# A change to a kernel

A Trainium2 kernel in raw Bass. Each change is traced through the code before it is run; then its result is given, and at the end why.

## The inputs

From the reference program:

~~~python
kernel_name = 'mk_xattn_seq_d1_seqx_r8_1d617c'
~~~

The reference program's inputs, by name, type and shape:

~~~text
x: float32 [64, 64, 256]
ctx_2048: float32 [64, 64, 256]
L0_xattn_ln1_w: float32 [256]
L0_xattn_ln1_b: float32 [256]
L0_xattn_ln2_w: float32 [256]
L0_xattn_ln2_b: float32 [256]
L0_xattn_maa_x: float32 [256]
L0_xattn_maa_w1: float32 [256, 160]
L0_xattn_maa_w2: float32 [5, 32, 256]
L0_xattn_maa_stack: float32 [5, 256]
L0_xattn_time_decay: float32 [256]
L0_xattn_decay_w1: float32 [256, 64]
L0_xattn_decay_w2: float32 [64, 256]
L0_xattn_faaaa: float32 [32, 8]
L0_xattn_Wr: float32 [256, 256]
L0_xattn_Wk: float32 [256, 256]
L0_xattn_Wv: float32 [256, 256]
L0_xattn_Wg: float32 [256, 256]
L0_xattn_Wo: float32 [256, 256]
L0_xattn_gn_w: float32 [256]
L0_xattn_gn_b: float32 [256]
L0_xattn_ffn_maa_k: float32 [256]
L0_xattn_ffn_maa_r: float32 [256]
L0_xattn_ffn_Wk: float32 [256, 256]
L0_xattn_ffn_Wr: float32 [256, 256]
L0_xattn_ffn_Wv: float32 [256, 256]
~~~

## The kernel

This version passes the check below. Parts that the changes do not touch are left out, as marked.

~~~python
from contextlib import ExitStack
import concourse.bass as bass
from concourse import mybir
F32 = mybir.dt.float32
ALU = mybir.AluOpType
ACT = mybir.ActivationFunctionType
B, L, E, H = 64, 64, 256, 32
S = E // H
LORA, DECAY = 32, 64
EPS = 1e-5
ROOT = 16
assert ROOT * ROOT == E
P = 128
FOLD, DFOLD = P // LORA, P // DECAY
HF = E // P
SEQS = [4, 6, 8, 8, 8, 8, 8, 8, 6]
FIRST = [sum(SEQS[:c]) for c in range(len(SEQS))]
NCH = len(SEQS)
NB = 8
T = NB * L
TT = T // P
assert sum(SEQS) == B and all(2 <= n <= NB and n * L % P == 0 for n in SEQS)
G4 = P // H
JH = S // G4
NQ = JH * HF
DVE_ORDER = [("a3", 3), ("mix4", 2), ("sc2", 3), ("sc3", 3), ("rs2", 3), ("rs3", 3), ("rk", 2), ("out", 4),
             ("att", 3), ("a0", 2), ("bonus", 2), ("cen", 3), ("shift", 1), ("sc0", 2), ("a1", 2), ("gate", 3),
             ("rs0", 2), ("mix0", 1), ("res", 3), ("mix1", 1), ("sc1", 2), ("mix2", 1), ("rs1", 2), ("a2", 2),
             ("mix3", 1), ("shift2", 3)]
PE_ORDER = [("P4", 2), ("W1", 1), ("X01", 1), ("WO", 3), ("S0", 2), ("X2", 1), ("P0", 1), ("X3", 1), ("S1", 2),
            ("T2", 3), ("P1", 1), ("X4", 1), ("RR", 3), ("D1", 1), ("KK", 3), ("D2", 1), ("P3", 1), ("Y2", 3),
            ("S2", 2), ("S3", 2), ("CB", 1), ("T1", 0), ("M", 2), ("VR", 2)]
ACT_ORDER = [("w", 2), ("r", 2), ("nrm", 1), ("xn", 1), ("sq", 3), ("rstd", 3), ("tg", 2), ("th", 1),
             ("st", 0), ("st2", 3), ("v", 1), ("nrm2", 3), ("xn2", 3), ("k", 1), ("rr", 3), ("thd", 1),
             ("kk", 3)]
POOL_ORDER = [("rd2", 4), ("s03", 3), ("ad3", 2), ("ad4", 2), ("rd1", 1), ("ad0", 1), ("s00", 2), ("ay", 4),
              ("s01", 2), ("s02", 2), ("ad1", 1)]
SP_ORDER = [("lx", 2), ("vst", 3), ("sx2", 5), ("vl0", 3), ("vl1", 3), ("lr", 4)]
LAGS = 5
ADDED = (0, 1, 3, 4)
MIXED = {0: 1, 1: 2, 3: 4, 4: 5}
FILL = 2
BY_DMA = (1, 3, 4)
VECS = ["ln1_w", "ln1_b", "ln2_w", "ln2_b", "maa_x", "maa0", "maa1", "maa2", "maa3", "maa4",
        "time_decay", "u", "gn_w", "gn_b", "ffn_k", "ffn_r"]
COL = {name: HF * n for n, name in enumerate(VECS)}
MIX_K, MIX_W, MIX_V, MIX_R, MIX_G = range(5)
MIXES = [MIX_V, MIX_K, MIX_W, MIX_R, MIX_G]
LARGE = ["Wv", "Wk", "Wr", "Wg", "Wo", "Fr", "Fk", "Fv"]
def extent(c):
    return SEQS[c], SEQS[c] * L, SEQS[c] * L // P
def build(nc, x, prev, s0, vecs, w1, w2, dw1, dw2, large, consts, out):
    vscr = nc.dram_tensor("v_scratch", [2, E * T], F32, kind="Internal").ap()
    with ExitStack() as ctx:
        def sb(name, shape):
            return ctx.enter_context(nc.sbuf_tensor(name, shape, F32))
        def sem(name):
            return ctx.enter_context(nc.semaphore(name))
        prev_sb = sb("prev_sb", [P, 2, HF, B])
        s0_sb = sb("s0_sb", [P, HF, S, B])
        vec_sb = sb("vec_sb", [P, HF * len(VECS)])
        w1_sb = sb("w1_sb", [P, HF, 5 * LORA])
        w2_sb, w24_sb = sb("w2_sb", [P, E]), sb("w24_sb", [P, FOLD, E])
        dw1_sb = sb("dw1_sb", [P, HF, DECAY])
        dw2_sb = sb("dw2_sb", [P, DFOLD, E])
        large_sb = sb("large_sb", [P, len(LARGE), HF, E])
        const_sb = sb("const_sb", [P, 2 * P + HF * P + HF * H])
        eps_sb = sb("eps_sb", [P, 1])
        eps_row = sb("eps_row", [P, 1])
        neg_half = sb("neg_half", [P, TT])
        ident = const_sb[:, 0:P]
        head_mean = const_sb[:, P:2 * P]
        sum_u_wide = const_sb[:, 2 * P:2 * P + HF * P].rearrange("p (a m) -> p a m", a=HF)
        sum_k = const_sb[:, 2 * P + HF * P:].rearrange("p (a m) -> p a m", a=HF)
        x_tok = sb("x_tok", [P, 2, TT, E])
        mean1 = sb("mean1", [P, TT])
        var1 = sb("var1", [P, TT])
        rs1 = sb("rs1", [P, TT])
        sh1 = sb("sh1", [P, TT])
        xhat = sb("xhat", [P, TT, E])
        xn = sb("xn", [P, 2, HF, T])
        sx = sb("sx", [P, HF, T])
        mix = sb("mix", [P, HF, T])
        th = sb("th", [P, 2, T])
        x5 = sb("x5", [P, 4, HF, T])
        v_sb = sb("v_sb", [P, JH, T])
        k_sb = sb("k_sb", [P, 2, HF, T])
        r_sb = sb("r_sb", [P, 2, HF, T])
        w_sb = sb("w_sb", [P, 2, HF, NB, L])
        thd = sb("thd", [P, T // DFOLD])
        sg = sb("sg", [P, 2, JH, T])
        bonus = sb("bonus", [P, 2, JH, T])
        vrep = sb("vrep", [P, HF, S * T])
        kv = sb("kv", [P, 2, G4, NB, L])
        att = sb("att", [P, JH, T])
        sq = sb("sq", [P, JH, T])
        rstd = sb("rstd", [P, T])
        xres = sb("xres", [P, TT, E])
        mean2 = sb("mean2", [P, TT])
        var2 = sb("var2", [P, TT])
        rs2 = sb("rs2", [P, TT])
        sh2 = sb("sh2", [P, TT])
        xn2 = sb("xn2", [P, HF, T])
        xk = sb("xk", [P, HF, T])
        xr = sb("xr", [P, HF, T])
        trr = sb("trr", [P, TT, E])
        ob = sb("ob", [P, TT, E])
        pa = ctx.enter_context(nc.psum_tensor("pa", [P, 2, T], F32))
        pb = ctx.enter_context(nc.psum_tensor("pb", [P, 2, T], F32))
        pc = ctx.enter_context(nc.psum_tensor("pc", [P, 2, T], F32))
        patt = ctx.enter_context(nc.psum_tensor("patt", [P, JH, T], F32))
        pc_tok = pc[:, :, :].rearrange("p a (t e) -> p (a t) e", e=E)
        in_const, in_vec, in_prev, in_w1, in_w2, in_dw, in_s0 = [
            sem(n) for n in ("in_const", "in_vec", "in_prev", "in_w1", "in_w2", "in_dw", "in_s0")]
        in_vk, in_rg, in_late = [sem(n) for n in ("in_vk", "in_rg", "in_late")]
        LARGE_PARTS = [(["Wv", "Wk"], in_vk), (["Wr", "Wg"], in_rg), (["Wo", "Fv"], in_late)]
        x_in = [sem("x_in0"), sem("x_in1")]
        res_in, v_stored, v_in, out_stored = sem("res_in"), sem("v_stored"), sem("v_in"), sem("out_stored")
        inited, s0_put = sem("inited"), sem("s0_put")
        scale1_ready, shift1_ready, scale2_ready, shift2_ready = [sem(n) for n in ("scale1_ready", "shift1_ready", "scale2_ready", "shift2_ready")]
        mean1_ready, var1_ready, xhat_ready, sx_ready, mix_ready = [sem(n) for n in ("mean1_ready", "var1_ready", "xhat_ready", "sx_ready", "mix_ready")]
        mixed, rk_ready, bonus_ready, sg_ready = [sem(n) for n in ("mixed", "rk_ready", "bonus_ready", "sg_ready")]
        x5_ready = {n: sem(f"x5_ready{n}") for n in ADDED}
        x5_added = {n: sem(f"x5_added{n}") for n in ADDED}
        kv_ready, state_ready, rs_ready = [sem(n) for n in ("kv_ready", "state_ready", "rs_ready")]
        att_ready, cen_ready, scaled, y_ready, x2_ready = [sem(n) for n in ("att_ready", "cen_ready", "scaled", "y_ready", "x2_ready")]
        mean2_ready, var2_ready, xhat2_ready, sx2_ready, xk_ready, xr_ready = [sem(n) for n in ("mean2_ready", "var2_ready", "xhat2_ready", "sx2_ready", "xk_ready", "xr_ready")]
        gated, out_ready, u_put, fv_put, ln_put = [sem(n) for n in ("gated", "out_ready", "u_put", "fv_put", "ln_put")]
        x2_stored, y_added, squared1, squared2 = [sem(n) for n in ("x2_stored", "y_added", "squared1", "squared2")]
        xn_ready, th_ready, v_ready, k_ready, thd_ready, r_ready = [sem(n) for n in ("xn_ready", "th_ready", "v_ready", "k_ready", "thd_ready", "r_ready")]
        e_ready, w_ready, sq_ready, ln_ready, rstd_ready = [sem(n) for n in ("e_ready", "w_ready", "sq_ready", "ln_ready", "rstd_ready")]
        xn2_ready, trr_ready, relu_ready, kk_ready = [sem(n) for n in ("xn2_ready", "trr_ready", "relu_ready", "kk_ready")]
        t1_done, w1_done, x_done, pv_done, pk_done, d1_done, pr_done, d2_done, pg_done, cb_done = [
            sem(n) for n in ("t1_done", "w1_done", "x_done", "pv_done", "pk_done", "d1_done", "pr_done", "d2_done", "pg_done", "cb_done")]
        summed, mean_done, var_done, wo_done, t2_done, rr_done, kk_done, y2_done = [
            sem(n) for n in ("summed", "mean_done", "var_done", "wo_done", "t2_done", "rr_done", "kk_done", "y2_done")]
        rk, kk_buf, xhat2, sx2, e_buf = th, sq, ob, sq, mix
        def vec(name, half):
            return vec_sb[:, COL[name] + half:COL[name] + half + 1]
        def weight(name, kt):
            return large_sb[:, LARGE.index(name), kt, :]
        def whole(name):
            return large_sb[:, LARGE.index(name)].rearrange("p a e -> p (a e)")
        def by_seq(ap):
            return ap.rearrange("p (b t) -> p b t", t=L)
        v_in_half = [v_in, sem("v_in1")]
        def x5_slot(n):
            return n % 4
        def dma_adds(c, n):
            return c >= FILL and n in BY_DMA
        def wait_x5(engine, c, n):
            if dma_adds(c, n):
                engine.wait_ge(x5_added[n], 16 * (c + 1 - FILL))
            else:
                engine.wait_ge(x5_ready[n], min(c + 1, FILL) if n in BY_DMA else c + 1)
        def tokens(dram, c):
            n = extent(c)[1]
            return dram[FIRST[c] * L:FIRST[c] * L + n, :].rearrange("(t p) e -> p t e", p=P)
        block = ctx.enter_context(nc.Block())
        @block.sync
        def _(sp):
            def scratch(c, p):
                n = extent(c)[1]
                return vscr[p, 0:E * n].rearrange("(h d t) -> h d t", h=H, d=S)
            def load_x(c, p):
                if c >= 2:
                    sp.wait_ge(xhat_ready, c - 1)
                sp.dma_start(x_tok[:, p, 0:extent(c)[2]], tokens(x, c)).then_inc(x_in[p], 16)
            def load_large(names, done):
                lo, hi = LARGE.index(names[0]), LARGE.index(names[-1]) + 1
                sp.dma_start(large_sb[:, lo:hi, :, :], large[:, lo:hi]).then_inc(done, 16)
            def load_next(c, p):
                if c >= 2:
                    load_x(c, p)
            def store_v(c, p):
                sp.wait_ge(v_ready, c + 1)
                for j in range(JH):
                    sp.dma_start(scratch(c, p)[:, G4 * j:G4 * (j + 1), :].rearrange("h d t -> d h t"),
                                 v_sb[:, j, 0:extent(c)[1]]).then_inc(v_stored, 16)
            def load_v(c, p, half):
                if half == 0:
                    sp.wait_ge(v_stored, 16 * JH * (c + 1))
                if c >= 1:
                    sp.wait_ge(kv_ready, NQ * (c - 1) + (NQ - 1 if half == 0 else NQ))
                heads = H // HF
                n = extent(c)[1]
                src = scratch(c, p).rearrange("h d t -> h (d t)")[half * heads:(half + 1) * heads]
                src = src.unsqueeze(1).broadcast_to([heads, S, S * n])
                sp.dma_start(vrep[:, half, 0:S * n], src).then_inc(v_in_half[half], 16)
            def load_res(c, p):
                if c >= 1:
                    sp.wait_ge(x2_stored, 16 * c)
                    sp.wait_ge(xhat2_ready, c)
                sp.dma_start(xres[:, 0:extent(c)[2], :], tokens(x, c)).then_inc(res_in, 16)
            def store_x2(c, p):
                if c < NCH - 1:
                    sp.wait_ge(x2_ready, c + 1)
                    sp.dma_start(tokens(out, c), xres[:, 0:extent(c)[2], :]).then_inc(x2_stored, 16)
                    return
                sp.wait_ge(out_ready, 1)
                sp.dma_start(tokens(out, c), ob[:, 0:extent(c)[2], :]).then_inc(out_stored, 16)
            load_x(0, 0)
            sp.dma_start(const_sb[:, :], consts).then_inc(in_const, 16)
            sp.dma_start(vec_sb[:, :], vecs).then_inc(in_vec, 16)
            sp.dma_start(prev_sb[:, :, :, :], prev).then_inc(in_prev, 16)
            sp.dma_start(w1_sb[:, :, :], w1).then_inc(in_w1, 16)
            sp.dma_start(w2_sb[:, :], w2[:, 0]).then_inc(in_w2, 16)
# ... lines 208 to 228 left out
        def _(pool):
            pool.memset(w_sb[:, :, :, :, 0:1], 0.0).then_inc(inited, 1)
            pool.memset(eps_sb[:, :], EPS).then_inc(inited, 1)
            pool.memset(eps_row[:, :], E * EPS).then_inc(inited, 1)
            pool.memset(neg_half[:, :], -0.5).then_inc(inited, 1)
            pool.wait_ge(inited, 4)
            def add_xn(c, n):
                if not dma_adds(c, n):
                    return
                pool.wait_ge(mixed, 5 * c + MIXED[n])
                nt = extent(c)[1]
                pool.dma_start(x5[:, x5_slot(n), :, 0:nt], xn[:, c % 2, :, 0:nt], accum_op=ALU.add).then_inc(x5_added[n], 16)
            def token_scale(c, var, rs, done, var_ready, used):
                pool.wait_ge(var_ready, c + 1)
                if c >= 1:
                    pool.wait_ge(used, c)
                n = extent(c)[2]
                pool.tensor_tensor(rs[:, 0:n], var[:, 0:n], neg_half[:, 0:n], ALU.pow).then_inc(done, 1)
            def put_s0(c, q):
                j, half = divmod(q, HF)
                if c > 0 or q >= 2:
                    pool.wait_ge(summed, NQ * c + q - 1)
                if c == 0 and q == 0:
                    pool.wait_ge(in_s0, 16)
                nb = extent(c)[0]
                pool.tensor_copy(kv[:, q % 2, :, 0:nb, 0],
                                 s0_sb[:, half, G4 * j:G4 * (j + 1), FIRST[c]:FIRST[c] + nb]).then_inc(s0_put, 1)
            def add_y(c):
                if c == NCH - 1:
                    return
                pool.wait_ge(gated, c + 1)
                pool.wait_ge(x2_stored, 16 * (c + 1))
                pool.dma_start(tokens(out, c), trr[:, 0:extent(c)[2], :], accum_op=ALU.add).then_inc(y_added, 16)
            stages = {
                "ay": add_y, **{f"ad{n}": (lambda c, n=n: add_xn(c, n)) for n in ADDED},
# ... lines 264 to 271 left out
        def _(dve):
            def a_shift(c, p):
# ... lines 274 to 276 left out
                if c == 0:
                    dve.wait_ge(in_prev, 16)
                dve.tensor_tensor(seqs[0][:, :, :, 0], prev_sb[:, 1, :, FIRST[c]:FIRST[c] + nb], seqs[1][:, :, :, 0], ALU.subtract)
                dve.tensor_tensor(seqs[0][:, :, :, 1:L], seqs[1][:, :, :, 0:L - 1], seqs[1][:, :, :, 1:L], ALU.subtract).then_inc(sx_ready, 1)
                dve.wait_ge(sx_ready, c + 1)
                if c >= 1:
# ... lines 283 to 288 left out
            def mix_half(c, n, a, src):
                g, nt = MIXES[n], extent(c)[1]
                return dve.scalar_tensor_tensor(out=x5[:, x5_slot(n), a, 0:nt], in0=src[:, 0:nt], scalar=vec(f"maa{g}", a),
                                                in1=sx[:, a, 0:nt], op0=ALU.add, op1=ALU.mult)
            def add_xn(c, n):
                nt = extent(c)[1]
                if not dma_adds(c, n):
                    dve.wait_ge(mixed, 5 * c + MIXED[n])
                    dst = x5[:, x5_slot(n), :, 0:nt]
                    dve.tensor_tensor(dst, dst, xn[:, c % 2, :, 0:nt], ALU.add).then_inc(x5_ready[n], 1)
            def a_mix(c, p, n):
                dve.wait_ge(x_done, 4 * c + (4 if n == 4 else 1))
                if n == 4:
                    dve.wait_ge(pv_done, c + 1)
                elif c >= 1:
                    dve.wait_ge(pg_done if n == 0 else pk_done, c)
                src = pa if n == 0 else pb
                for a in range(HF):
                    ins = mix_half(c, n, a, src[:, a])
                ins.then_inc(mixed, 1)
                add_xn(c, n)
            def a_mix_pair(c, p, a):
                dve.wait_ge(x_done, 4 * c + 2 + a)
                if a == 0 and c >= 1:
                    dve.wait_ge(d1_done, c)
                    dve.wait_ge(pr_done, c)
                mix_half(c, 2, a, pb[:, 0])
                mix_half(c, 3, a, pb[:, 1]).then_inc(mixed, 1)
                if a == HF - 1:
                    add_xn(c, 3)
            def a_rk(c, p):
                dve.wait_ge(r_ready, c + 1)
                dve.wait_ge(k_ready, c + 1)
                dve.wait_ge(x_done, 4 * (c + 1))
                n = extent(c)[1]
                dve.tensor_tensor(rk[:, :, 0:n], r_sb[:, p, :, 0:n], k_sb[:, p, :, 0:n], ALU.mult).then_inc(rk_ready, 1)
            def a_bonus(c, p):
                dve.wait_ge(cb_done, c + 1)
                if c >= 2:
                    dve.wait_ge(att_ready, c - 1)
                n = extent(c)[1]
                dve.tensor_tensor(bonus[:, p, :, 0:n], v_sb[:, :, 0:n], pb[:, 0:1, 0:n].broadcast_to([P, JH, n]), ALU.mult).then_inc(bonus_ready, 1)
            def b_products(c, p, q):
                j, half = divmod(q, HF)
                dve.wait_ge(k_ready, c + 1)
                dve.wait_ge(v_in_half[half], 16 * (c + 1))
                if c > 0 or q >= 2:
                    dve.wait_ge(summed, NQ * c + q - 1)
                nb, n = extent(c)[0:2]
                kk = by_seq(k_sb[:, p, half, 0:n])[:, :, 0:L - 1].unsqueeze(1).broadcast_to([P, G4, nb, L - 1])
                vv = vrep[:, half, 0:S * n].rearrange("p (d b t) -> p d b t", d=S, t=L)
                dve.tensor_tensor(kv[:, q % 2, :, 0:nb, 1:L], vv[:, G4 * j:G4 * (j + 1), :, 0:L - 1], kk, ALU.mult).then_inc(kv_ready, 1)
            def b_scan(c, p, q):
                dve.wait_ge(kv_ready, NQ * c + q + 1)
                dve.wait_ge(s0_put, NQ * c + q + 1)
                dve.wait_ge(w_ready, c + 1)
                nb = extent(c)[0]
                for d in range(G4):
                    flat = kv[:, q % 2, d, 0:nb].rearrange("p b t -> p (b t)")
                    ins = dve.tensor_tensor_scan(flat, w_sb[:, p, q % HF, 0:nb].rearrange("p b t -> p (b t)"), flat, 0.0, ALU.mult, ALU.add)
                ins.then_inc(state_ready, 1)
            def b_read(c, p, q):
                dve.wait_ge(state_ready, NQ * c + q + 1)
                dve.wait_ge(r_ready, c + 1)
                nb, n = extent(c)[0:2]
                flat = kv[:, q % 2, :, 0:nb].rearrange("p d b t -> p d (b t)")
                dve.tensor_tensor(flat, flat, r_sb[:, p, q % HF:q % HF + 1, 0:n].broadcast_to([P, G4, n]), ALU.mult).then_inc(rs_ready, 1)
            def c_att(c, p):
                dve.wait_ge(summed, NQ * (c + 1))
                if c >= 1:
                    dve.wait_ge(wo_done, c)
                dve.wait_ge(bonus_ready, c + 1)
                n = extent(c)[1]
                dve.tensor_tensor(att[:, :, 0:n], patt[:, :, 0:n], bonus[:, p, :, 0:n], ALU.add).then_inc(att_ready, 1)
            def c_center(c, p):
                dve.wait_ge(mean_done, c + 1)
                n = extent(c)[1]
                dve.tensor_tensor(att[:, :, 0:n], att[:, :, 0:n], pc[:, 0:1, 0:n].broadcast_to([P, JH, n]), ALU.subtract).then_inc(cen_ready, 1)
            def c_gate(c, p):
                dve.wait_ge(rstd_ready, c + 1)
                n = extent(c)[1]
                for j in range(JH):
                    ins = dve.scalar_tensor_tensor(out=att[:, j, 0:n], in0=att[:, j, 0:n], scalar=vec("gn_w", j),
                                                   in1=rstd[:, 0:n], op0=ALU.mult, op1=ALU.mult)
                ins.then_inc(scaled, 1)
                dve.wait_ge(scaled, c + 1)
                dve.wait_ge(sg_ready, c + 1)
                for j in range(JH):
                    ins = dve.scalar_tensor_tensor(out=att[:, j, 0:n], in0=att[:, j, 0:n], scalar=vec("gn_b", j),
                                                   in1=sg[:, p, j, 0:n], op0=ALU.add, op1=ALU.mult)
                ins.then_inc(y_ready, 1)
            def c_res(c, p):
                dve.wait_ge(wo_done, c + 1)
                dve.wait_ge(res_in, 16 * (c + 1))
                n = extent(c)[2]
                dve.tensor_tensor(xres[:, 0:n, :], xres[:, 0:n, :], pc_tok[:, 0:n], ALU.add).then_inc(x2_ready, 1)
            def c_shift(c, p):
                dve.wait_ge(xn2_ready, c + 1)
                nb, n = extent(c)[0:2]
                seqs = [ap[:, :, 0:n].rearrange("p a (b t) -> p a b t", t=L) for ap in (sx2, xn2)]
                dve.tensor_tensor(seqs[0][:, :, :, 0], prev_sb[:, 0, :, FIRST[c]:FIRST[c] + nb], seqs[1][:, :, :, 0], ALU.subtract)
                dve.tensor_tensor(seqs[0][:, :, :, 1:L], seqs[1][:, :, :, 0:L - 1], seqs[1][:, :, :, 1:L], ALU.subtract).then_inc(sx2_ready, 1)
                dve.wait_ge(sx2_ready, c + 1)
                for dst, name, done in ((xr, "ffn_r", xr_ready), (xk, "ffn_k", xk_ready)):
                    for a in range(HF):
                        ins = dve.scalar_tensor_tensor(out=dst[:, a, 0:n], in0=sx2[:, a, 0:n], scalar=vec(name, a),
                                                       in1=xn2[:, a, 0:n], op0=ALU.mult, op1=ALU.add)
                    ins.then_inc(done, 1)
            def c_out(c, p):
                dve.wait_ge(y2_done, c + 1)
                dve.wait_ge(trr_ready, c + 1)
                n = extent(c)[2]
                dve.scalar_tensor_tensor(out=trr[:, 0:n, :], in0=trr[:, 0:n, :], scalar=1.0, in1=pc_tok[:, 0:n],
                                         op0=ALU.add, op1=ALU.mult).then_inc(gated, 1)
                if c == NCH - 1:
                    dve.wait_ge(gated, c + 1)
                    dve.wait_ge(t2_done, c + 1)
                    dve.tensor_tensor(ob[:, 0:n, :], trr[:, 0:n, :], xres[:, 0:n, :], ALU.add).then_inc(out_ready, 1)
            dve.wait_ge(in_vec, 16)
            stages = {
                "shift": a_shift, "rk": a_rk, "bonus": a_bonus,
                **{f"mix{n}": (lambda c, p, n=n: a_mix(c, p, n)) for n in (0, 1, 4)},
                "mix2": lambda c, p: a_mix_pair(c, p, 0), "mix3": lambda c, p: a_mix_pair(c, p, 1),
                **{f"a{q}": (lambda c, p, q=q: b_products(c, p, q)) for q in range(NQ)},
                **{f"sc{q}": (lambda c, p, q=q: b_scan(c, p, q)) for q in range(NQ)},
                **{f"rs{q}": (lambda c, p, q=q: b_read(c, p, q)) for q in range(NQ)},
# ... lines 415 to 420 left out
        def _(act):
            def moments(c, src, mean, var, scratch, mean_ready, squared, var_ready, used):
                if c >= 1:
                    act.wait_ge(used, c)
                for t in range(extent(c)[2]):
                    ins = act.activation(scratch[:, t, :], src[:, t, :], ACT.Copy, scale=-1.0 / E, accum_out=mean[:, t:t + 1])
                ins.then_inc(mean_ready, 1)
                act.wait_ge(mean_ready, c + 1)
                for t in range(extent(c)[2]):
                    ins = act.activation(scratch[:, t, :], src[:, t, :], ACT.Square, bias=mean[:, t:t + 1], accum_out=var[:, t:t + 1])
                ins.then_inc(squared, 1)
                act.wait_ge(squared, c + 1)
                act.activation(var[:, 0:extent(c)[2]], var[:, 0:extent(c)[2]], ACT.Identity, bias=eps_row[:, 0:1]).then_inc(var_ready, 1)
            def a_moments(c, p):
                act.wait_ge(x_in[p], 16 * (c // 2 + 1))
                if c >= 1:
                    act.wait_ge(t1_done, c)
                moments(c, x_tok[:, p], mean1, var1, xhat, mean1_ready, squared1, var1_ready, xhat_ready)
            def c_moments(c, p):
                act.wait_ge(x2_ready, c + 1)
                if c >= 1:
                    act.wait_ge(t2_done, c)
                moments(c, xres, mean2, var2, xhat2, mean2_ready, squared2, var2_ready, xhat2_ready)
            def normalize(c, src, mean, rs, sh, dst, scale_ready, shift_ready, done):
                act.wait_ge(scale_ready, c + 1)
                for t in range(extent(c)[2]):
                    ins = act.activation(sh[:, t:t + 1], mean[:, t:t + 1], ACT.Copy, scale=rs[:, t:t + 1])
                ins.then_inc(shift_ready, 1)
                act.wait_ge(shift_ready, c + 1)
                for t in range(extent(c)[2]):
                    ins = act.activation(dst[:, t, :], src[:, t, :], ACT.Identity, scale=rs[:, t:t + 1],
                                         bias=sh[:, t:t + 1])
                ins.then_inc(done, 1)
            def a_norm(c, p):
                normalize(c, x_tok[:, p], mean1, rs1, sh1, xhat, scale1_ready, shift1_ready, xhat_ready)
            def c_norm(c, p):
                normalize(c, xres, mean2, rs2, sh2, xhat2, scale2_ready, shift2_ready, xhat2_ready)
            def a_xn(c, p):
                act.wait_ge(t1_done, c + 1)
                if c >= 2:
                    for n in ADDED:
                        wait_x5(act, c - 2, n)
                    act.wait_ge(mix_ready, c - 1)
                    act.wait_ge(d1_done, c - 1)
                n = extent(c)[1]
                for a in range(HF):
                    ins = act.activation(xn[:, p, a, 0:n], pa[:, a, 0:n], ACT.Identity, bias=vec("ln1_b", a), scale=vec("ln1_w", a))
                ins.then_inc(xn_ready, 1)
            def put_u():
                act.wait_ge(in_const, 16)
                for a in range(HF):
                    ins = act.activation(sum_u_wide[:, a], sum_u_wide[:, a], ACT.Copy, scale=vec("u", a))
                ins.then_inc(u_put, 1)
            def a_tanh(c, p):
                if c == 0:
                    put_u()
                act.wait_ge(w1_done, c + 1)
                if c >= 1:
                    act.wait_ge(cb_done, c)
                n = extent(c)[1]
                act.activation(th[:, 0, 0:n], pb[:, 0, 0:n], ACT.Tanh)
                act.activation(th[:, 1, 0:n // FOLD], pb[:, 1, 0:n // FOLD], ACT.Tanh).then_inc(th_ready, 1)
            def a_v(c, p):
                act.wait_ge(pv_done, c + 1)
                if c >= 1:
                    act.wait_ge(bonus_ready, c)
                    act.wait_ge(v_stored, 16 * JH * c)
                n = extent(c)[1]
                act.activation(v_sb[:, :, 0:n], pa[:, :, 0:n], ACT.Copy).then_inc(v_ready, 1)
            def a_k(c, p):
                act.wait_ge(pk_done, c + 1)
                if c >= 2:
                    act.wait_ge(kv_ready, NQ * (c - 1))
                n = extent(c)[1]
                act.activation(k_sb[:, p, :, 0:n], pa[:, :, 0:n], ACT.Copy).then_inc(k_ready, 1)
            def a_thd(c, p):
                act.wait_ge(d1_done, c + 1)
                nf = extent(c)[1] // DFOLD
                act.activation(thd[:, 0:nf], pa[:, 0, 0:nf], ACT.Tanh).then_inc(thd_ready, 1)
            def a_r(c, p):
                act.wait_ge(pr_done, c + 1)
                if c >= 2:
                    act.wait_ge(rs_ready, NQ * (c - 1))
                n = extent(c)[1]
                act.activation(r_sb[:, p, :, 0:n], pa[:, :, 0:n], ACT.Copy).then_inc(r_ready, 1)
            def a_w(c, p):
                act.wait_ge(d2_done, c + 1)
                if c >= 1:
                    act.wait_ge(w_ready, c)
                nb, n = extent(c)[0:2]
                for a in range(HF):
                    ins = act.activation(e_buf[:, a, 0:n], pb[:, a, 0:n], ACT.Exp, bias=vec("time_decay", a))
                ins.then_inc(e_ready, 1)
                act.wait_ge(e_ready, c + 1)
                if c >= 2:
                    act.wait_ge(state_ready, NQ * (c - 1))
                if c < 2:
                    act.wait_ge(inited, 4)
                act.activation(w_sb[:, p, :, 0:nb, 1:L],
                               e_buf[:, :, 0:n].rearrange("p a (b t) -> p a b t", t=L)[:, :, :, 0:L - 1],
                               ACT.Exp, scale=-1.0).then_inc(w_ready, 1)
            def a_gate(c, p):
                act.wait_ge(pg_done, c + 1)
                if c >= 2:
                    act.wait_ge(y_ready, c - 1)
                n = extent(c)[1]
                act.activation(sg[:, p, :, 0:n], pa[:, :, 0:n], ACT.Silu).then_inc(sg_ready, 1)
            def c_sq(c, p):
                act.wait_ge(cen_ready, c + 1)
                n = extent(c)[1]
                act.activation(sq[:, :, 0:n], att[:, :, 0:n], ACT.Square).then_inc(sq_ready, 1)
            def c_rstd(c, p):
                act.wait_ge(var_done, c + 1)
                if c >= 1:
                    act.wait_ge(scaled, c)
                n = extent(c)[1]
                act.activation(rstd[:, 0:n], pc[:, 1, 0:n], ACT.Ln, bias=eps_sb[:, 0:1]).then_inc(ln_ready, 1)
                act.wait_ge(ln_ready, c + 1)
                act.activation(rstd[:, 0:n], rstd[:, 0:n], ACT.Exp, scale=-0.5).then_inc(rstd_ready, 1)
            def c_xn(c, p):
                act.wait_ge(t2_done, c + 1)
                if c >= 1:
                    act.wait_ge(xk_ready, c)
                n = extent(c)[1]
                for a in range(HF):
                    ins = act.activation(xn2[:, a, 0:n], pc[:, a, 0:n], ACT.Identity, bias=vec("ln2_b", a), scale=vec("ln2_w", a))
                ins.then_inc(xn2_ready, 1)
            def c_rr(c, p):
                act.wait_ge(rr_done, c + 1)
                if c == 0:
                    act.wait_ge(in_late, 16)
                    act.activation(whole("Fv"), whole("Fv"), ACT.Copy, scale=0.5).then_inc(fv_put, 1)
                else:
                    act.wait_ge(y_added, 16 * c)
                n = extent(c)[2]
                act.activation(trr[:, 0:n, :], pc_tok[:, 0:n], ACT.Tanh, scale=0.5).then_inc(trr_ready, 1)
            def c_kk(c, p):
                act.wait_ge(kk_done, c + 1)
                if c >= 1:
                    act.wait_ge(y2_done, c)
                n = extent(c)[1]
                act.activation(kk_buf[:, :, 0:n], pc[:, :, 0:n], ACT.Relu).then_inc(relu_ready, 1)
                act.wait_ge(relu_ready, c + 1)
                act.activation(kk_buf[:, :, 0:n], kk_buf[:, :, 0:n], ACT.Square).then_inc(kk_ready, 1)
            act.wait_ge(in_vec, 16)
            for name in ("ln1_w", "ln2_w"):
                both = vec_sb[:, COL[name]:COL[name] + HF]
                ins = act.activation(both, both, ACT.Copy, scale=float(ROOT))
            ins.then_inc(ln_put, 1)
            act.wait_ge(ln_put, 1)
            act.wait_ge(inited, 4)
            stages = {
                "st": a_moments, "st2": c_moments, "nrm": a_norm, "xn": a_xn, "th": a_tanh, "v": a_v, "k": a_k, "thd": a_thd, "r": a_r, "w": a_w, "tg": a_gate,
                "sq": c_sq, "rstd": c_rstd, "nrm2": c_norm, "xn2": c_xn, "rr": c_rr, "kk": c_kk}
            for i in range(NCH + LAGS):
                for name, lag in ACT_ORDER:
                    if 0 <= i - lag < NCH:
                        stages[name](i - lag, (i - lag) % 2)
        @block.tensor
        def _(pe):
            def transposes(c, dst, src, done):
                for a in range(HF):
                    for t in range(extent(c)[2]):
                        ins = pe.transpose(dst[:, a, t * P:(t + 1) * P], src[:, t, a * P:(a + 1) * P], ident)
                ins.then_inc(done, 1)
            def project(c, dst, w, src, done):
                n = extent(c)[1]
                for m in range(HF):
                    for a in range(HF):
                        ins = pe.matmul(dst[:, m, 0:n], w(a)[:, m * P:(m + 1) * P], src[:, a, 0:n], start=(a == 0), stop=(a == HF - 1))
                ins.then_inc(done, 1)
            def project_tok(c, w, src, done):
                for t in range(extent(c)[2]):
                    for a in range(HF):
                        ins = pe.matmul(pc_tok[:, t], src[:, a, t * P:(t + 1) * P], w(a), start=(a == 0), stop=(a == HF - 1))
                ins.then_inc(done, 1)
            def t1(c, p):
                pe.wait_ge(xhat_ready, c + 1)
                if c >= 1:
                    pe.wait_ge(r_ready, c)
                transposes(c, pa, xhat, t1_done)
            def w1_unit(c, p):
# ... lines 603 to 608 left out
                for a in range(HF):
                    pe.matmul(pb[:, 0, 0:n], w1_sb[:, a, 0:P], mix[:, a, 0:n], start=(a == 0), stop=(a == HF - 1))
                nf = n // FOLD
                for a in range(HF):
# ... lines 613 to 615 left out
                ins.then_inc(w1_done, 1)
            def lora_half(c, n, a, dst):
                g, nt = MIXES[n], extent(c)[1]
                rows = slice(g * LORA, (g + 1) * LORA)
                return pe.matmul(dst[:, 0:nt], w2_sb[rows, a * P:(a + 1) * P], th[rows, 0, 0:nt], start=True, stop=True)
            def x01(c, p):
                pe.wait_ge(th_ready, c + 1)
                pe.wait_ge(xn_ready, c + 1)
                if c >= 1:
                    pe.wait_ge(sg_ready, c)
                if c == 0:
                    pe.wait_ge(in_w2, 32)
                for a in range(HF):
                    lora_half(c, 0, a, pa[:, a])
                    ins = lora_half(c, 1, a, pb[:, a])
                ins.then_inc(x_done, 1)
            def x23(c, p, a):
                pe.wait_ge(mixed, 5 * c + 2 + a)
                lora_half(c, 2, a, pb[:, 0])
                lora_half(c, 3, a, pb[:, 1]).then_inc(x_done, 1)
            def x4(c, p):
                pe.wait_ge(mixed, 5 * c + 4)
                nf = extent(c)[1] // FOLD
                for a in range(HF):
                    for f in range(FOLD):
                        ins = pe.matmul(pb[:, a, f * nf:(f + 1) * nf], w24_sb[:, f, a * P:(a + 1) * P], th[:, 1, 0:nf],
                                        start=True, stop=True)
                ins.then_inc(x_done, 1)
            def p_unit(c, p, n, name, freed, done):
                wait_x5(pe, c, n)
                if c == 0 and n in (0, 3):
                    pe.wait_ge(in_vk if n == 0 else in_rg, 16)
                if freed is not None:
                    pe.wait_ge(freed, c + 1)
                if n == 4 and c + 1 < NCH:
                    pe.wait_ge(xn_ready, c + 2)
                project(c, pa, lambda a: weight(name, a), x5[:, x5_slot(n)], done)
# ... lines 653 to 668 left out
            def d2(c, p):
                pe.wait_ge(thd_ready, c + 1)
                pe.wait_ge(mixed, 5 * (c + 1))
                n = extent(c)[1]
                nf = n // DFOLD
                for m in range(HF):
                    for f in range(DFOLD):
                        ins = pe.matmul(pb[:, m, f * nf:(f + 1) * nf], dw2_sb[:, f, m * P:(m + 1) * P], thd[:, 0:nf],
                                        start=True, stop=True)
                ins.then_inc(d2_done, 1)
            def cb(c, p):
                pe.wait_ge(rk_ready, c + 1)
                if c == 0:
                    pe.wait_ge(u_put, 1)
                pe.wait_ge(e_ready, c + 1)
                n = extent(c)[1]
                for a in range(HF):
                    ins = pe.matmul(pb[:, 0, 0:n], sum_u_wide[:, a, :], rk[:, a, 0:n], start=(a == 0), stop=(a == HF - 1))
                ins.then_inc(cb_done, 1)
            def sums(c, p, q):
                j, half = divmod(q, HF)
                pe.wait_ge(rs_ready, NQ * c + q + 1)
                if q == 0 and c >= 1:
                    pe.wait_ge(att_ready, c)
                nb, n = extent(c)[0:2]
                for d in range(G4):
                    ins = pe.matmul(patt[d * H:(d + 1) * H, j, 0:n], sum_k[:, half, :],
                                    kv[:, q % 2, d, 0:nb].rearrange("p b t -> p (b t)"), start=(half == 0), stop=(half == HF - 1))
                ins.then_inc(summed, 1)
            def mean(c, p):
                pe.wait_ge(att_ready, c + 1)
                if c >= 1:
                    pe.wait_ge(gated, c)
                n = extent(c)[1]
                for j in range(JH):
                    ins = pe.matmul(pc[:, 0, 0:n], head_mean, att[:, j, 0:n], start=(j == 0), stop=(j == JH - 1))
                ins.then_inc(mean_done, 1)
            def var(c, p):
                pe.wait_ge(sq_ready, c + 1)
                n = extent(c)[1]
                for j in range(JH):
                    ins = pe.matmul(pc[:, 1, 0:n], head_mean, sq[:, j, 0:n], start=(j == 0), stop=(j == JH - 1))
                ins.then_inc(var_done, 1)
            def wo(c, p):
                if c == 0:
                    pe.wait_ge(in_late, 16)
                pe.wait_ge(y_ready, c + 1)
                project_tok(c, lambda a: weight("Wo", a), att, wo_done)
            def t2(c, p):
                pe.wait_ge(xhat2_ready, c + 1)
                transposes(c, pc, xhat2, t2_done)
            def rr(c, p):
                pe.wait_ge(xr_ready, c + 1)
                project_tok(c, lambda a: weight("Fr", a), xr, rr_done)
            def kk(c, p):
                pe.wait_ge(xk_ready, c + 1)
                pe.wait_ge(trr_ready, c + 1)
                project(c, pc, lambda a: weight("Fk", a), xk, kk_done)
            def y2(c, p):
                pe.wait_ge(kk_ready, c + 1)
                if c == 0:
                    pe.wait_ge(fv_put, 1)
                project_tok(c, lambda a: weight("Fv", a), kk_buf, y2_done)
            pe.wait_ge(in_const, 16)
            stages = {
                "T1": t1, "W1": w1_unit, "X01": x01, "X2": lambda c, p: x23(c, p, 0), "X3": lambda c, p: x23(c, p, 1), "X4": x4,
                "P0": lambda c, p: p_unit(c, p, 0, "Wv", None, pv_done),
                "P1": lambda c, p: p_unit(c, p, 1, "Wk", v_ready, pk_done),
                "D1": d1, "D2": d2, "CB": cb,
                "P3": lambda c, p: p_unit(c, p, 3, "Wr", thd_ready, pr_done),
                "P4": lambda c, p: p_unit(c, p, 4, "Wg", r_ready, pg_done),
# ... lines 740 to 745 left out
def kernel(x, ctx_2048, **w):
    import numpy as np
    import concourse.bacc as bacc
    from concourse.bass_utils import run_bass_kernel_spmd as run
    w = {name[len("L0_xattn_"):]: np.asarray(a) for name, a in w.items()}
    x, state = np.asarray(x), np.asarray(ctx_2048)
    def halves(a):
        return np.ascontiguousarray(a.reshape(HF, P, -1).transpose(1, 0, 2))
    def dh(a):
        return a.reshape(*a.shape[:-1], H, S).swapaxes(-1, -2).reshape(a.shape)
    by_name = {"ln1_w": w["ln1_w"], "ln1_b": w["ln1_b"], "ln2_w": w["ln2_w"], "ln2_b": w["ln2_b"], "maa_x": w["maa_x"],
               **{f"maa{g}": w["maa_stack"][g] for g in range(5)}, "time_decay": w["time_decay"],
               "u": w["faaaa"].reshape(E), "gn_w": dh(w["gn_w"]), "gn_b": dh(w["gn_b"]),
               "ffn_k": w["ffn_maa_k"], "ffn_r": w["ffn_maa_r"]}
    vecs = np.concatenate([by_name[n].reshape(HF, P).T for n in VECS], axis=1)
    w1 = w["maa_w1"]
# ... lines 762 to 782 left out
    for name in list(arrays):
        a = np.ascontiguousarray(arrays.pop(name))
        arrays["in_" + name] = a
        args.append(nc.dram_tensor("in_" + name, a.shape, F32, kind="ExternalInput").ap())
    args.append(nc.dram_tensor("out", (B * L, E), F32, kind="ExternalOutput").ap())
# ... lines 788 to 791 left out
~~~

## The check

Each version is built for the chip and then run in the instruction-level simulator with its race detector on. The run must end, and the outputs must be finite and agree with the reference within bounds. A version can fail by a data race, a semaphore race, a deadlock, NaN or inf, wrong values, a read of memory that it has not written, or a refusal by the build. The simulator fills memory that was never written with NaN and refuses most reads of bytes that still belong to an earlier tile.

## Change 1, to the kernel above

~~~diff
--- before.py
+++ after.py
@@ -46,6 +46,7 @@
 COL = {name: HF * n for n, name in enumerate(VECS)}
 MIX_K, MIX_W, MIX_V, MIX_R, MIX_G = range(5)
 MIXES = [MIX_V, MIX_K, MIX_W, MIX_R, MIX_G]
+SHIFT_VECS = ["past_w", "past_b", "now_w", "now_b"]
 LARGE = ["Wv", "Wk", "Wr", "Wg", "Wo", "Fr", "Fk", "Fv"]
 def extent(c):
     return SEQS[c], SEQS[c] * L, SEQS[c] * L // P
@@ -59,24 +60,22 @@
         prev_sb = sb("prev_sb", [P, 2, HF, B])
         s0_sb = sb("s0_sb", [P, HF, S, B])
         vec_sb = sb("vec_sb", [P, HF * len(VECS)])
+        shift_sb = sb("shift_sb", [P, 2 * HF * len(SHIFT_VECS)])
         w1_sb = sb("w1_sb", [P, HF, 5 * LORA])
         w2_sb, w24_sb = sb("w2_sb", [P, E]), sb("w24_sb", [P, FOLD, E])
         dw1_sb = sb("dw1_sb", [P, HF, DECAY])
         dw2_sb = sb("dw2_sb", [P, DFOLD, E])
         large_sb = sb("large_sb", [P, len(LARGE), HF, E])
         const_sb = sb("const_sb", [P, 2 * P + HF * P + HF * H])
-        eps_sb = sb("eps_sb", [P, 1])
-        eps_row = sb("eps_row", [P, 1])
-        neg_half = sb("neg_half", [P, TT])
+        filled = sb("filled", [P, 2 + TT])
+        eps_sb, eps_row, neg_half = filled[:, 0:1], filled[:, 1:2], filled[:, 2:2 + TT]
         ident = const_sb[:, 0:P]
         head_mean = const_sb[:, P:2 * P]
         sum_u_wide = const_sb[:, 2 * P:2 * P + HF * P].rearrange("p (a m) -> p a m", a=HF)
         sum_k = const_sb[:, 2 * P + HF * P:].rearrange("p (a m) -> p a m", a=HF)
         x_tok = sb("x_tok", [P, 2, TT, E])
-        mean1 = sb("mean1", [P, TT])
-        var1 = sb("var1", [P, TT])
-        rs1 = sb("rs1", [P, TT])
-        sh1 = sb("sh1", [P, TT])
+        stats1 = sb("stats1", [P, 4, TT])
+        mean1, var1, rs1, sh1 = [stats1[:, i] for i in range(4)]
         xhat = sb("xhat", [P, TT, E])
         xn = sb("xn", [P, 2, HF, T])
         sx = sb("sx", [P, HF, T])
@@ -96,13 +95,12 @@
         sq = sb("sq", [P, JH, T])
         rstd = sb("rstd", [P, T])
         xres = sb("xres", [P, TT, E])
-        mean2 = sb("mean2", [P, TT])
-        var2 = sb("var2", [P, TT])
-        rs2 = sb("rs2", [P, TT])
-        sh2 = sb("sh2", [P, TT])
-        xn2 = sb("xn2", [P, HF, T])
+        stats2 = sb("stats2", [P, 4, TT])
+        mean2, var2, rs2, sh2 = [stats2[:, i] for i in range(4)]
+        past_r = sb("past_r", [P, HF, T])
         xk = sb("xk", [P, HF, T])
         xr = sb("xr", [P, HF, T])
+        prev_k = sb("prev_k", [P, HF, B])
         trr = sb("trr", [P, TT, E])
         ob = sb("ob", [P, TT, E])
         pa = ctx.enter_context(nc.psum_tensor("pa", [P, 2, T], F32))
@@ -124,19 +122,23 @@
         x5_added = {n: sem(f"x5_added{n}") for n in ADDED}
         kv_ready, state_ready, rs_ready = [sem(n) for n in ("kv_ready", "state_ready", "rs_ready")]
         att_ready, cen_ready, scaled, y_ready, x2_ready = [sem(n) for n in ("att_ready", "cen_ready", "scaled", "y_ready", "x2_ready")]
-        mean2_ready, var2_ready, xhat2_ready, sx2_ready, xk_ready, xr_ready = [sem(n) for n in ("mean2_ready", "var2_ready", "xhat2_ready", "sx2_ready", "xk_ready", "xr_ready")]
+        mean2_ready, var2_ready, xhat2_ready, xk_ready, xr_ready = [sem(n) for n in ("mean2_ready", "var2_ready", "xhat2_ready", "xk_ready", "xr_ready")]
+        prev_put, now_k_ready, now_r_ready, rest_ready, past_ready = [sem(n) for n in ("prev_put", "now_k_ready", "now_r_ready", "rest_ready", "past_ready")]
         gated, out_ready, u_put, fv_put, ln_put = [sem(n) for n in ("gated", "out_ready", "u_put", "fv_put", "ln_put")]
         x2_stored, y_added, squared1, squared2 = [sem(n) for n in ("x2_stored", "y_added", "squared1", "squared2")]
         xn_ready, th_ready, v_ready, k_ready, thd_ready, r_ready = [sem(n) for n in ("xn_ready", "th_ready", "v_ready", "k_ready", "thd_ready", "r_ready")]
         e_ready, w_ready, sq_ready, ln_ready, rstd_ready = [sem(n) for n in ("e_ready", "w_ready", "sq_ready", "ln_ready", "rstd_ready")]
-        xn2_ready, trr_ready, relu_ready, kk_ready = [sem(n) for n in ("xn2_ready", "trr_ready", "relu_ready", "kk_ready")]
+        trr_ready, relu_ready, kk_ready = [sem(n) for n in ("trr_ready", "relu_ready", "kk_ready")]
         t1_done, w1_done, x_done, pv_done, pk_done, d1_done, pr_done, d2_done, pg_done, cb_done = [
             sem(n) for n in ("t1_done", "w1_done", "x_done", "pv_done", "pk_done", "d1_done", "pr_done", "d2_done", "pg_done", "cb_done")]
         summed, mean_done, var_done, wo_done, t2_done, rr_done, kk_done, y2_done = [
             sem(n) for n in ("summed", "mean_done", "var_done", "wo_done", "t2_done", "rr_done", "kk_done", "y2_done")]
-        rk, kk_buf, xhat2, sx2, e_buf = th, sq, ob, sq, mix
+        rk, kk_buf, xhat2, past_k, e_buf, prev_r = th, sq, ob, sq, mix, prev_sb[:, 0]
         def vec(name, half):
             return vec_sb[:, COL[name] + half:COL[name] + half + 1]
+        def shift_vec(kind, name, half):
+            n = 2 * SHIFT_VECS.index(kind) + "rk".index(name)
+            return shift_sb[:, HF * n + half:HF * n + half + 1]
         def weight(name, kt):
             return large_sb[:, LARGE.index(name), kt, :]
         def whole(name):
@@ -382,18 +384,25 @@
                 dve.wait_ge(res_in, 16 * (c + 1))
                 n = extent(c)[2]
                 dve.tensor_tensor(xres[:, 0:n, :], xres[:, 0:n, :], pc_tok[:, 0:n], ALU.add).then_inc(x2_ready, 1)
+            def put_prev():
+                dve.wait_ge(in_prev, 16)
+                for a in range(HF):
+                    ins = dve.tensor_scalar(out=prev_k[:, a], in0=prev_sb[:, 0, a], scalar1=vec("ffn_k", a), scalar2=None, op0=ALU.mult)
+                ins.then_inc(prev_put, 1)
+                dve.wait_ge(prev_put, 1)
+                for a in range(HF):
+                    ins = dve.tensor_scalar(out=prev_r[:, a], in0=prev_sb[:, 0, a], scalar1=vec("ffn_r", a), scalar2=None, op0=ALU.mult)
+                ins.then_inc(prev_put, 1)
             def c_shift(c, p):
-                dve.wait_ge(xn2_ready, c + 1)
+                if c == 0:
+                    put_prev()
+                    dve.wait_ge(prev_put, 2)
                 nb, n = extent(c)[0:2]
-                seqs = [ap[:, :, 0:n].rearrange("p a (b t) -> p a b t", t=L) for ap in (sx2, xn2)]
-                dve.tensor_tensor(seqs[0][:, :, :, 0], prev_sb[:, 0, :, FIRST[c]:FIRST[c] + nb], seqs[1][:, :, :, 0], ALU.subtract)
-                dve.tensor_tensor(seqs[0][:, :, :, 1:L], seqs[1][:, :, :, 0:L - 1], seqs[1][:, :, :, 1:L], ALU.subtract).then_inc(sx2_ready, 1)
-                dve.wait_ge(sx2_ready, c + 1)
-                for dst, name, done in ((xr, "ffn_r", xr_ready), (xk, "ffn_k", xk_ready)):
-                    for a in range(HF):
-                        ins = dve.scalar_tensor_tensor(out=dst[:, a, 0:n], in0=sx2[:, a, 0:n], scalar=vec(name, a),
-                                                       in1=xn2[:, a, 0:n], op0=ALU.mult, op1=ALU.add)
-                    ins.then_inc(done, 1)
+                for now, before, first, made, done in ((xr, past_r, prev_r, now_r_ready, xr_ready), (xk, past_k, prev_k, now_k_ready, xk_ready)):
+                    dve.wait_ge(made, c + 1)
+                    now, before = [ap[:, :, 0:n].rearrange("p a (b t) -> p a b t", t=L) for ap in (now, before)]
+                    dve.tensor_tensor(now[:, :, :, 0], now[:, :, :, 0], first[:, :, FIRST[c]:FIRST[c] + nb], ALU.add)
+                    dve.tensor_tensor(now[:, :, :, 1:L], now[:, :, :, 1:L], before[:, :, :, 0:L - 1], ALU.add).then_inc(done, 1)
             def c_out(c, p):
                 dve.wait_ge(y2_done, c + 1)
                 dve.wait_ge(trr_ready, c + 1)
@@ -540,11 +549,15 @@
             def c_xn(c, p):
                 act.wait_ge(t2_done, c + 1)
                 if c >= 1:
-                    act.wait_ge(xk_ready, c)
-                n = extent(c)[1]
-                for a in range(HF):
-                    ins = act.activation(xn2[:, a, 0:n], pc[:, a, 0:n], ACT.Identity, bias=vec("ln2_b", a), scale=vec("ln2_w", a))
-                ins.then_inc(xn2_ready, 1)
+                    act.wait_ge(rr_done, c)
+                    act.wait_ge(kk_done, c)
+                    act.wait_ge(y2_done, c)
+                n = extent(c)[1]
+                for now, before, name, done in ((xr, past_r, "r", now_r_ready), (xk, past_k, "k", now_k_ready)):
+                    for a in range(HF):
+                        act.activation(before[:, a, 0:n], pc[:, a, 0:n], ACT.Identity, bias=shift_vec("past_b", name, a), scale=shift_vec("past_w", name, a))
+                        ins = act.activation(now[:, a, 0:n], pc[:, a, 0:n], ACT.Identity, bias=shift_vec("now_b", name, a), scale=shift_vec("now_w", name, a))
+                    ins.then_inc(done, 1)
             def c_rr(c, p):
                 act.wait_ge(rr_done, c + 1)
                 if c == 0:
@@ -568,6 +581,18 @@
                 ins = act.activation(both, both, ACT.Copy, scale=float(ROOT))
             ins.then_inc(ln_put, 1)
             act.wait_ge(ln_put, 1)
+            for name in "rk":
+                for a in range(HF):
+                    act.activation(shift_vec("past_w", name, a), vec("ffn_" + name, a), ACT.Copy, scale=vec("ln2_w", a))
+                    ins = act.activation(shift_vec("past_b", name, a), vec("ffn_" + name, a), ACT.Copy, scale=vec("ln2_b", a))
+            ins.then_inc(past_ready, 1)
+            act.wait_ge(past_ready, 1)
+            for name in "rk":
+                for a in range(HF):
+                    act.activation(shift_vec("now_w", name, a), shift_vec("past_w", name, a), ACT.Identity, scale=-1.0, bias=vec("ln2_w", a))
+                    ins = act.activation(shift_vec("now_b", name, a), shift_vec("past_b", name, a), ACT.Identity, scale=-1.0, bias=vec("ln2_b", a))
+            ins.then_inc(rest_ready, 1)
+            act.wait_ge(rest_ready, 1)
             act.wait_ge(inited, 4)
             stages = {
                 "st": a_moments, "st2": c_moments, "nrm": a_norm, "xn": a_xn, "th": a_tanh, "v": a_v, "k": a_k, "thd": a_thd, "r": a_r, "w": a_w, "tg": a_gate,
@@ -718,6 +743,7 @@
                 pe.wait_ge(xhat2_ready, c + 1)
                 transposes(c, pc, xhat2, t2_done)
             def rr(c, p):
+                pe.wait_ge(now_k_ready, c + 1)
                 pe.wait_ge(xr_ready, c + 1)
                 project_tok(c, lambda a: weight("Fr", a), xr, rr_done)
             def kk(c, p):
~~~

### Trace

1. Hunks in order.
   - New list `SHIFT_VECS`, four names.
   - New `shift_sb`. `eps_sb`, `eps_row` and `neg_half` become slices of `filled`. `mean1..sh1` become rows of `stats1`.
   - `mean2..sh2` become rows of `stats2`. `xn2` is replaced by `past_r`. New `prev_k`.
   - Semaphores `sx2_ready` and `xn2_ready` go. `prev_put`, `now_k_ready`, `now_r_ready`, `rest_ready` and `past_ready` come. Alias `past_k` is `sq`, alias `prev_r` is `prev_sb[:, 0]`. New helper `shift_vec`.
   - DVE: `put_prev`, and a rewritten `c_shift`.
   - ACT: `c_xn` writes `past_r`, `xr`, `past_k`, `xk` from PSUM `pc`, with new waits.
   - ACT preamble: builds the `shift_sb` columns.
   - PE `rr`: one added wait on `now_k_ready`.

2. Does the SBUF total still fit? Per partition, with T=512, TT=4, E=256, B=64, the bytes before are:
   - `prev_sb` 1024, `s0_sb` 4096, `vec_sb` 128, `w1_sb` 1280, `w2_sb` and `w24_sb` 5120, `dw1_sb` 512, `dw2_sb` 2048, `large_sb` 16384, `const_sb` 2304, the three constants 24: sum 32920.
   - `x_tok` 8192, stats 64, `xhat` 4096, `xn` 8192, `sx`, `mix` and `th` 12288, `x5` 16384, `v_sb` 4096, `k_sb`, `r_sb` and `w_sb` 24576, `thd` 1024, `sg` and `bonus` 16384: running 128216.
   - `vrep` 32768, `kv` 16384, `att` and `sq` 8192, `rstd` 2048, `xres` 4096, stats 64, `xn2`, `xk` and `xr` 12288, `trr` and `ob` 8192: 212248.

   The SBUF page of the Trainium skill gives 224 KiB less 16 KiB of descriptor scratch, which is about 208 KiB. The change adds 64 for `shift_sb` and 512 for `prev_k`; `past_r` equals `xn2`. That makes 212824, so hardly any bytes remain. If each tensor were rounded up to 32 bytes, `filled` takes 32 instead of 24 and both stats tensors stay at 64, giving 212832. It fits either way; without the merging of small tensors the rounded sum would have been 213024.

3. Are the views legal under their old names? `eps_sb` is `filled[:, 0:1]`, shape [P,1], and `pool.memset(eps_sb[:, :], EPS)` still addresses two dims. `neg_half` is [P,4] and `neg_half[:, 0:n]` slices it. `stats1[:, i]` is [P,4], so `mean[:, t:t + 1]` and `var[:, 0:n]` hold. The bytes stay disjoint: Pool writes row 2 (`rs`), ACT writes rows 0, 1 and 3. Packing creates no overlap.

4. `shift_vec` indices: `n = 2 * SHIFT_VECS.index(kind) + "rk".index(name)` runs 0..7, so columns `2n + half` run 0..15 of 16. All 16 are distinct and all are written: the first loop writes kinds past_w and past_b, columns 0..7; the second writes now_w and now_b, columns 8..15.

5. Is the ACT preamble ordered against itself? `ln2_w` is scaled in place and `act.wait_ge(ln_put, 1)` closes that. `past_w = ffn * ln2_w` reads the scaled value after it. `act.wait_ge(past_ready, 1)` stands before the second loop reads the past columns, and `act.wait_ge(rest_ready, 1)` before any stage uses the now columns. Each increment sits on the last instruction of its loop, and the ScalarE queue is strict FIFO (PSUM page of the Trainium skill). `vec("ffn_r")` arrives under `act.wait_ge(in_vec, 16)`. Operands are [P,1] scale and bias pointers, which ACTIVATE takes.

6. Is the algebra right? The old result was `sx2 * f + xn2`, with `sx2` = xn2[t-1] − xn2[t]. That equals xn2[t](1−f) + xn2[t-1]f. The normalised value is pc·w + b. Past gives pc·(f·w) + f·b. Now uses `scale=-1.0, bias=vec("ln2_w", a)`, so w − f·w, and likewise b − f·b. DVE adds past of token t−1 for columns 1..63, and `first` for column 0. `first` must be prev·f: `prev_k` uses `ffn_k`, `prev_r` uses `ffn_r`. The values agree, and ROOT is inside w in both halves.

7. `put_prev` overwrites its own source. `prev_k[:, a]` is made from `prev_sb[:, 0, a]`, then `dve.wait_ge(prev_put, 1)`, then the in-place multiply by `ffn_r`. Could the in-place write overtake the earlier read? The wait requires completion of the last `prev_k` instruction on a FIFO queue. `dve.wait_ge(prev_put, 2)` stands before the first use. `a_shift` on its printed line reads `prev_sb[:, 1, ...]`, the other half. `tensor_scalar` with one pointer scalar is ordinary. It runs once, at c=0, under `in_prev`.

8. `c_shift` at c=0, 256 tokens, nb=4: `now` views are [P,2,4,64], `first[:, :, 0:4]` is [P,2,4]. At c=4, FIRST is 26 and nb is 8, slice 26:34. At c=8, FIRST is 58 and nb 6, slice 58:64, inside B. The two adds touch disjoint columns of `now`, so neither reads the other's output. `done` is on the second, which is also the only reader of `before`.

9. Does the write of `past_k` clobber `sq`? In `c_xn(c)` on ACT, prior users of those bytes are `var(c)` on PE and `y2(c-1)`. `c_rstd(c)` precedes it in `ACT_ORDER` and waits `var_done` c+1. `act.wait_ge(y2_done, c)` covers the other. Next, `c_kk(c)` writes Relu into `sq`: it waits `kk_done` c+1, and `kk` waits `xk_ready` c+1, set after DVE has read `past_k`. Then `c_sq(c+1)` needs `cen_ready` c+2, behind `mean(c+1)`, behind `gated` c+1, behind `y2_done` c+1. Every handover is chained.

10. `xr`, `xk` and `past_r` are now written by ACT. PE read them last in `rr(c-1)` and `kk(c-1)`; the waits are `rr_done` c and `kk_done` c. DVE's last write and its read of `past_r` come before `xr_ready`, which `rr(c-1)` waited for. For c=1 the values are 1 and 1; for c=8 they are 8 and 8. The old `xk_ready` wait guarded the removed `xn2` and has nothing left to guard.

11. Does `rr` overwrite `pc` too early? ACT reads `pc` in eight activations; `xr_ready` alone implies only the first four. Formerly `xr_ready` implied all reads were finished through `xn2_ready`. The added `pe.wait_ge(now_k_ready, c + 1)` sits on the eighth, so all reads precede the first matmul of `rr`. The bank collision question ends there; DVE does not touch `pc` in this span.

12. Can the new waits form a cycle? ACT at `xn2`(c) waits for chunk c−1's rr, kk, y2. ACT already passed `c_rr(c-1)` and `c_kk(c-1)`, the latter giving `kk_ready`, which `y2(c-1)` needs; at c=1 `fv_put` was given in `c_rr(0)`. Moreover `mean(c)` already needs `gated` c. `rr(c)` on PE needs `now_k_ready`, which ACT gives with no DVE help after `now_r_ready`. DVE `shift2` is last in its order and waits only ACT. No cycle appears.

13. Leftover names: printed code no longer uses `xn2`, `sx2`, `xn2_ready` or `sx2_ready`. The left-out lines of `a_shift`, `w1_unit` and `kernel` cannot be checked. Each new semaphore has a single incrementing engine, and its waits count upward.

14. Weighing: no fault was found. The riskiest new access is ACT's early write of `past_k` into `sq`, closed by `act.wait_ge(y2_done, c)` together with the earlier `var_done` wait. Next is the reuse of `pc` by `rr`, closed by the `now_k_ready` wait. Space is tight but sums below the limit. The forecast is a pass.

Verdict before the run: it passes the check (chance of passing: 93 in 100).

### Result

The version passed the check.

## Why change 1 passed

A near version failed with a data race:

~~~text
PsumBankConflict: PSUM bank conflict (core 0): PE WRITE(pc) and the earlier Activation READ(pc) both use PSUM bank 4, partitions 0-31, and nothing orders them: the earlier instruction is Activation instruction #115 and engine PE is only synchronized with Activation instructions through #113.
Prior Instruction I-1661 : ACT Activation out=[dt.float32@xk_set:[[1024, 128], [1, 256]]] in=[dt.float32@pc_set:[[1024, 128], [1, 256]], dt.float32@shift_sb_set+14:[[16, 128], [1, 1]], dt.float32@shift_sb_set+10:[[16, 128], [1, 1]], 0] func=ActivationFunctionType.Identity 
[cut]
~~~

From that version to this one:

~~~diff
--- before.py
+++ after.py
@@ -744,4 +744,5 @@
                 transposes(c, pc, xhat2, t2_done)
             def rr(c, p):
+                pe.wait_ge(now_k_ready, c + 1)
                 pe.wait_ge(xr_ready, c + 1)
                 project_tok(c, lambda a: weight("Fr", a), xr, rr_done)
~~~

The place most easily broken is the reuse of PSUM `pc` by `rr`. `c_xn` now reads `pc` in eight activations: four for "r", whose last increments `now_r_ready`, then four for "k", whose last increments `now_k_ready`. In `c_shift` the "r" pass waits only for `now_r_ready` before it gives `xr_ready`, so `pe.wait_ge(xr_ready, c + 1)` covers only the first four reads. Before the change `xn2_ready` stood behind all reads of `pc`.

The added `pe.wait_ge(now_k_ready, c + 1)` sits on the eighth activation, so no matmul of `rr` starts before the last read.

The near version lacks that line. Its message names PE write against an Activation read of `pc` in bank 4, with PE synchronized through #113 only. I-1661 writes `xk` with bias column 14 and scale column 10, which are now_b and now_w for "k", half 0. That is the sixth activation of `c_xn`; #113 being the fourth fits, since #115 is two later. The 256-wide operand fits chunk 0, where four sequences give 256 tokens.

The rule is the PSUM page's: two engines must not touch one bank and quadrant at once. The message applies it. The simulator pass settles nothing about the chip.

The trace in hindsight. The forecast was right. Step 11 decided it: it counted eight reads, saw that `xr_ready` implies only the first four, and closed the gap with the `now_k_ready` wait, the very line the near version lacks. Step 12 is false in saying that `shift2` "waits only ACT": at chunk 0 it also waits for the DMA through `in_prev` and for its own `prev_put`. The conclusion of no cycle stands, since neither depends on a later ACT stage. Step 10 is also inexact: PE never reads `past_r`, and DVE's last write of `xk` comes before `xk_ready`, not before `xr_ready`. Its conclusion stands, since `kk(c-1)` waits for `xk_ready` and `c_xn` waits for `kk_done`. The space sum recounts to 212824 bytes, against about 208 KiB. The pass settles the doubts about space, leftover names in the left-out lines, and the sharing of `sq` for this checker.

To carry over. When one completion semaphore is split into two so that a consumer can start early, check whether the old one also protected a shared PSUM source, and make the next writer of that bank wait for the last read, not only for its own input.
